# A change to a kernel

A Trainium2 kernel in raw Bass. Each change is traced through the code before it is run; then its result is given, and at the end why.

## The inputs

From the reference program:

~~~python
kernel_name = 'mk_decoder_preln_d1_seqx_r8_92bb44'
~~~

The reference program's inputs, by name, type and shape:

~~~text
x: float32 [8, 256, 256]
ctx_1024: float32 [8, 64, 128]
mask_BxS2_bf1: bool [8, 64]
L0_attn_weight_qkv: float32 [3072, 256]
L0_attn_weight_proj: float32 [256, 2048]
L0_xattn_Wq: float32 [256, 2048]
L0_xattn_Wk: float32 [128, 1024]
L0_xattn_Wv: float32 [128, 1024]
L0_xattn_Wo: float32 [2048, 256]
L0_ffn_gate_kernel: float32 [256, 8]
L0_ffn_w0_kernel: float32 [8, 256, 512]
L0_ffn_w1_kernel: float32 [8, 256, 512]
L0_ffn_wo_kernel: float32 [8, 512, 256]
~~~

## The kernel

This version passes the check below. Parts that the changes do not touch are left out, as marked.

~~~python
import math
from contextlib import ExitStack
import concourse.bass as bass
from concourse import mybir
F32 = mybir.dt.float32
F32R = mybir.dt.float32r
BF16 = mybir.dt.bfloat16
I32 = mybir.dt.int32
U8 = mybir.dt.uint8
ALU = mybir.AluOpType
ACT = mybir.ActivationFunctionType
AX_X = mybir.AxisListType.X
P = 128
EPS = 1e-5
NEG = -1e30
# ... lines 16 to 24 left out
def keep_busy(pe, out, square, times):
    for _ in range(times):
        pe.matmul(out, square, square, start=True, stop=True, skip_group_check=True)
# ... lines 28 to 33 left out
class Banks:
# ... lines 35 to 42 left out
    def count(self, name):
        return self.at[name][1]
def self_attention(nc, cm, w_qkv, w_proj):
    S, HID, NT, D, HC = cm.S, cm.HID, cm.NT, P, cm.HC
    NH = w_proj.shape[1]
    NKV = (w_qkv.shape[2] // D - NH) // 2
    QPG = NH // NKV
    PAIRS, TP, TT = cm.PAIRS, cm.TP, cm.TT
    SCALE = float(D) ** -0.5
    UNITS = 2 * NH
    GROUPS = UNITS // QPG
    ALL = PAIRS * UNITS
    CW = P + 2 * P
    AFTER = 9
    LAG = 3
    x_all, ident, bank = cm.x_all, cm.ident, cm.bank
    hole, wide, high_end = cm.Room(cm, "a", cm.Z_AT, cm.KEEP_AT), cm.Room(cm, "a", cm.W_AT + 16384, cm.WO_AT), \
        cm.Room(cm, "a", cm.WO_AT + 4096, cm.END)
    def sem(name):
        return cm.sems.enter_context(nc.semaphore("a_" + name))
    nobody = hole.tile("nobody", [P, cm.ROW])
    causal = hole.tile("causal", [P, CW])
    prob = hole.tile("prob", [P, 3, CW])
    negmax = hole.tile("negmax", [P, 4, 2])
    rowsum = hole.tile("rowsum", [P, 4, 2])
    rinv = hole.tile("rinv", [P, 4, 2])
# ... lines 69 to 108 left out
    masked_ready, exp_done = sem("masked_ready"), sem("exp_done")
    rinv_ready, prob_ready = sem("rinv_ready"), sem("prob_ready")
    y_full, x_updated = [sem("y_full0"), sem("y_full1")], [sem("x_updated0"), sem("x_updated1")]
    first = [(("xt", 0, 0), "q"), (("xt", 0, 1), "t"), (("k", 0, 0), "o0"), (("q", 0, 0, 0), "o1"),
             (("q", 0, 0, 1), "y0"), (("q", 0, 0, 2), "q")]
# ... lines 114 to 186 left out
    def attention_sync(sp):
        sp.dma_start(x_all[:, 0:TT, :], x_v[:, 0:TT, :]).then_inc(x_loaded, 16)
        for n in PIECES:
            sp.dma_start(staged[n], view[n]).then_inc(w_loaded[n], 16)
        sp.dma_start(x_all[:, TT:, :], x_v[:, TT:, :]).then_inc(x_rest_loaded, 16)
# ... lines 192 to 197 left out
        sp.dma_start(cm.out[NT * P:, :], nobody[:, 0:HID]).then_inc(cm.cleared, 16)
        last = ("xt", PAIRS - 1, 1)
        sp.wait_ge(full[banks.bank(last)], banks.count(last))
        cm.load_cross_keys(sp)
    def attention_gpsimd(pool):
        pool.memset(ident[:], 0.0).then_inc(ident_made, 1)
# ... lines 204 to 209 left out
        for at in (0, 2 * P):
            pool.affine_select(out=causal[:, at:at + P], in_=causal[:, at:at + P], compare_op=ALU.is_ge,
                               fill=NEG, base=0, pattern=[[-1, P]], channel_multiplier=1)\
# ... lines 213 to 222 left out
        for s in range(2, ALL + 2):
            u = s - 2
            pool.wait_ge(rinv_ready, u + 1)
            for i, (a, b) in enumerate(((0, P), (P, CW))):
                pool.tensor_tensor(prob[:, u % 3, a:b], prob[:, u % 3, a:b],
                                   rinv[:, u % 4, i:i + 1].to_broadcast([P, b - a]), ALU.mult)\
                    .then_inc(prob_ready, 1)
            if s % UNITS == 14 and s // UNITS + 1 < PAIRS:
                power(s // UNITS + 1)
    def attention_scalar(act, tail):
        def high(name):
            n = banks.bank(name)
            dst, width = dst_of(name)
            src = bank[n][:, 0:width]
            if name[0] == "q":
                src = by_block(name)[:, :, 1, :]
            elif len(dst.hi.shape) == 3:
                src = src.rearrange("p (a b) -> p a b", a=dst.hi.shape[1])
            act.wait_ge(full[n], banks.count(name))
            act.activation(dst.hi, src, ACT.Copy).then_inc(half[n], 1)
            if name[0] in ("q", "k"):
                act.activation(first_block(name), by_block(name)[:, :, 0, :], ACT.Copy).then_inc(half[n], 1)
        def split_hi(n):
            act.wait_ge(w_loaded[n], 16)
            act.activation(part[n].hi, staged[n], ACT.Copy).then_inc(w_hi, 1)
        def exponential(u):
            act.wait_ge(masked_ready, 2 * (u + 1))
            if u >= 3:
                act.wait_ge(full["t"], banks.count(("t", u - 3)))
            for i, (a, b) in enumerate(((0, P), (P, CW))):
                act.activation(prob[:, u % 3, a:b], masked[:, u % 2, a:b], ACT.Exp, scale=-1.0,
                               bias=negmax[:, u % 4, i:i + 1],
                               accum_out=rowsum[:, u % 4, i:i + 1]).then_inc(exp_done, 1)
# ... lines 256 to 279 left out
    def attention_vector(dve, tail):
        def low(name):
            n = banks.bank(name)
            dst, width = dst_of(name)
            src = bank[n][:, 0:width]
            if name[0] == "q":
                src = by_block(name)[:, :, 1, :]
            elif len(dst.lo.shape) == 3:
                src = src.rearrange("p (a b) -> p a b", a=dst.lo.shape[1])
            dve.wait_ge(half[n], halves(n, name))
            dve.tensor_tensor(dst.lo, src, dst.hi.bitcast(F32), ALU.subtract).then_inc(free[n], 1)
# ... lines 291 to 294 left out
        def stats(p, t):
            dve.bn_stats(ln_stats[:, t, :], x_all[:, p * TT + t, :]).then_inc(stats_done, 1)
# ... lines 297 to 302 left out
        def normalize(p, t):
            dve.wait_ge(rstd_ready, p + 1)
            dve.tensor_scalar(xn[:, t, :], x_all[:, p * TT + t, :], ln_mv[:, t, 0:1], ln_rstd[:, t:t + 1],
                              ALU.subtract, ALU.mult).then_inc(xn_ready, 1)
        def invert(u):
            dve.wait_ge(exp_done, 2 * (u + 1))
            dve.reciprocal(rinv[:, u % 4, :], rowsum[:, u % 4, :]).then_inc(rinv_ready, 1)
        def residual(p, b):
            dve.wait_ge(y_full[b], p + 1)
            xt = x_all[:, p * TT + 2 * b:p * TT + 2 * b + 2, :]
            dve.tensor_tensor(xt, bank[("y0", "y1")[b]][:].rearrange("p (t k) -> p t k", t=2), xt, ALU.add)\
                .then_inc(x_updated[b], 1)
# ... lines 315 to 329 left out
        for s in range(STEPS):
# ... lines 331 to 335 left out
            if s < ALL:
                n = banks.bank(("s", s))
                dve.wait_ge(full[n], banks.count(("s", s)))
# ... lines 339 to 366 left out
    def attention_tensor(pe, tail):
        def wait_free(name):
            n, count = banks.at[name]
# ... lines 370 to 374 left out
            else:
                pe.wait_ge(free[n], count - 1)
        def copied(name):
            n, count = banks.at[name]
            pe.wait_ge(free[n], count)
        def fill(name):
            what, p = name[0], name[1]
            n = banks.bank(name)
            wait_free(name)
            if what == "xt":
                for t in range(TT):
                    ins = pe.transpose(bank[n][:, t * P:(t + 1) * P], xn[:, t, name[2] * P:(name[2] + 1) * P],
                                       ident[:])
            elif what == "v":
                t = name[2]
                for c in range(HC):
                    ins = mm3(pe, bank[n][:], xnT[:, c, t * P:(t + 1) * P], WqkvT[:, c, V_AT:Q_AT],
                              c == 0, c == HC - 1)
            else:
                col = K_AT + name[2] * D if what == "k" else Q_AT + (QPG * name[2] + name[3]) * D
                for c in range(HC):
                    ins = mm3(pe, bank[n][:], WqkvT[:, c, col:col + D], xnT[:, c, :], c == 0, c == HC - 1)
            ins.then_inc(full[n], 1)
        def scores(u):
            p, g, b, i = unit(u)
            n = banks.bank(("s", u))
            wait_free(("s", u))
            if b == 0:
                copied(("q", p, g, i))
                if i == 0:
                    copied(("k", p, g))
            pe.matmul(bank[n][:, 0:P], q_first[:, i, b, :], k_first[:, g, b, :], start=True, stop=True,
                      skip_group_check=True)
            mm3(pe, bank[n][:, P:CW], qT[:, i, b, :], kT[:, g, b * S:b * S + S], True, True).then_inc(full[n], 1)
        def transposes(u):
            pe.wait_ge(prob_ready, 2 * (u + 1))
            wait_free(("t", u))
            for j in range(3):
                ins = pe.transpose(bank["t"][:, j * P:(j + 1) * P], prob[:, u % 3, j * P:(j + 1) * P], ident[:])
            ins.then_inc(full["t"], 1)
# ... lines 415 to 488 left out
    def projected(eng):
        last = max((s for s in range(ALL) if fill_at(s)))
        eng.wait_ge(full[banks.bank(fill_at(last))], banks.count(fill_at(last)))
    def transposed(eng):
        eng.wait_ge(full["t"], banks.count(("t", ALL - 1)))
    def summed(eng):
        eng.wait_ge(full["o1"], banks.count(("o", GROUPS * PAIRS - 1, 1)))
# ... lines 496 to 501 left out
        self.at, self.last, self.counts = {}, {}, {}
# ... lines 503 to 506 left out
        self.last[bank] = name
# ... lines 508 to 525 left out
def cross_and_experts(nc, cm, mask, Wq, Wk, Wv, Wo, gate, w0, w1, we):
    HID, NT, HC, PAIRS, TP, TT, S = cm.HID, cm.NT, cm.HC, cm.PAIRS, cm.TP, cm.TT, cm.S
    D = P
    S2 = mask.shape[1]
    NH = Wq.shape[1]
    NG = Wk.shape[1] // D
    KP = 2 * S2
    SCALE = float(D) ** -0.5
# ... lines 534 to 536 left out
    x_all, ident, bank, slots, out = cm.x_all, cm.ident, cm.bank, cm.slots, cm.out
# ... lines 538 to 540 left out
    ROW = cm.ROW
# ... lines 542 to 549 left out
    GROUPS = [(p * TT, TT) for p in range(PAIRS - 1)] + [(NT - TT, TT // 2), (NT - TT // 2, TT // 2)]
    GL = len(GROUPS) - 1
    group_of = {first + i: g for g, (first, n) in enumerate(GROUPS) for i in range(n)}
    def sem(name):
        return cm.sems.enter_context(nc.semaphore("b_" + name))
# ... lines 555 to 563 left out
    early = room(wo_room.at, wo_room.at + NG * KP * 4)
# ... lines 565 to 572 left out
    prob = room(cm.PROB_AT, cm.END).tile("prob", [P, 2, NH * S2])
    small = room(cm.SMALL_AT, cm.W_AT)
    bias_at = small.at
    bias = small.tile("bias", [P, PAIRS * KP], F32R)
# ... lines 577 to 579 left out
    rinv = small.tile("rinv", [P, 2, NH])
# ... lines 581 to 588 left out
    g_rstd = small.tile("g_rstd", [P, TT])
    g_shift = small.tile("g_shift", [P, TT])
    gate_w = small.tile("gate", [P, HC, E])
# ... lines 592 to 614 left out
    packed = [(zone_z, None), (zone_x, None), (zone_z, zone_y),
              (zone_x[:, 0:2, :], zone_x[:, 2:4, :]), (zone_n[:, 0:2, :], zone_n[:, 2:4, :])]
    rowsT_at = [cm.X_AT, cm.X_AT + pair_bytes, cm.XN_AT, cm.XN_AT, cm.PROB_AT + 64]
    rowsT = [room(at, cm.END).tile("rowsT%d" % g, [P, HC, n * P])
             for g, (at, (_, n)) in enumerate(zip(rowsT_at, GROUPS))]
# ... lines 620 to 622 left out
    before = late.tile("before", [P, E, E])
# ... lines 624 to 638 left out
    W_all = room(cm.W_AT, cm.WO_AT).tile("W", [P, 2 * E, 2, HC * MLP], F32R)
    W = Split(W_all[:, :, 0, :], W_all[:, :, 1, :])
    We = room(cm.WO_AT, cm.PT_HI_AT).tile("We", [P, E, MC, HID])
    rows = room(cm.Z_AT, cm.SMALL_AT).tile("rows", [P, ROWBUFS, ROW])
    loop = room(cm.PT_HI_AT, cm.XN_AT)
    xT = loop.split("xT", [P, 2, HC, P])
    y = loop.tile("y", [P, 2, HID])
# ... lines 646 to 651 left out
    free = {n: sem("free_" + n) for n in bank if n != "y0"}
    wo_loaded, wv_loaded, gate_loaded = sem("wo_loaded"), sem("wv_loaded"), sem("gate_loaded")
    consts = sem("consts")
    mask_ready, share_ready = sem("mask_ready"), sem("share_ready")
    ctx_masked = sem("ctx_masked")
# ... lines 657 to 662 stand in the diff
    g_shift_ready, rows_packed, rows_again = sem("g_shift_ready"), sem("rows_packed"), sem("rows_again")
    x_stored, ids_ready = sem("x_stored"), sem("ids_ready")
    routed, taken_ready, gap_ready, gap_exp = sem("routed"), sem("taken_ready"), sem("gap_ready"), sem("gap_exp")
    first_weight, second_weight, pos_ready = sem("first_weight"), sem("second_weight"), sem("pos_ready")
    sofar_ready = sem("sofar_ready")
    scattered = [sem("scattered%d" % g) for g in range(len(GROUPS))]
# ... lines 669 to 677 left out
    H0_BANKS, H1_BANKS, XT_BANK, IT_BANK, Y_BANK = ("q", "t"), ("s0", "s1"), "o0", "o1", "y0"
# ... lines 679 to 682 left out
    start = [("v", 0, 0), ("v", 0, 1)] + [("vw", 0, g) for g in range(3)] + \
            [("xt", 0, c) for c in range(HC)] + [("vw", 0, g) for g in range(3, NG)]
    def fills_at(p, t, part):
        fills = []
        if p + 1 < PAIRS:
            fills = [(name[0], p + 1) + name[1:] for name in {
                (0, 0): [], (0, 1): [], (1, 0): [("k", 0), ("v", 0)], (1, 1): [("k", 1), ("v", 1)],
                (2, 0): [("vw", g) for g in range(2)], (2, 1): [("vw", g) for g in range(2, NG // 2)],
                (3, 0): [("xt", c) for c in range(HC)] + [("m", i) for i in range(3)],
# ... lines 692 to 694 left out
        if 1 <= p < PAIRS and (t, part) == (2, 0):
            fills = [("rt", p - 1, c) for c in range(HC)] + fills
        if 1 <= p < PAIRS and (t, part) == ((3, 0) if p + 1 < PAIRS else (2, 1)):
            fills = [("gate", p - 1, 0)] + fills
# ... lines 699 to 708 left out
    def fills_first(p, t):
        return p + 1 < PAIRS or (p, t) == (PAIRS - 1, 0)
    def early_fills(p, t):
        return [name for part in range(2) for name in fills_at(p, t, part) if name[0] not in ("rt", "rank")]
    def late_fills(p, t):
        return [name for part in range(2) for name in fills_at(p, t, part) if name[0] in ("rt", "rank")]
    def packs_at(p, t):
        return p - 1 if 1 <= p < PAIRS and t == 1 else GL - 1 if (p, t) == (PAIRS - 1, 3) else None
# ... lines 717 to 720 left out
    def places_at(p, t):
        if 2 <= p < PAIRS and t == 0:
            return p - 2
        return GL - 2 if (p, t) == (PAIRS - 1, 3) else None
    def second_at(p, t):
        return p - 2 if 2 <= p < PAIRS and t == 2 else None
    def again_by(g):
        return sum(n for (_, n), (_, b) in zip(GROUPS[:g + 1], packed) if b is not None)
    def earlier_tile(p, t, by):
        q = p * TT + t - by
        return divmod(q, TT) if 0 <= q < PAIRS * TT else None
    SLOTS = [(p, t) for p in range(PAIRS) for t in range(TT)] + [(PAIRS, 0), (PAIRS, 1)]
# ... lines 733 to 782 left out
    def count(q, j, c=0):
        return j + c if q is None else q * UNROLL + (j + c)
    def wait(eng, sem, q, j, c):
        if q is not None or j + c > 0:
            eng.wait_ge(sem, count(q, j, c))
# ... lines 788 to 800 left out
    with nc.Block() as block:
        @block.sync
        def _(sp):
# ... lines 804 to 808 left out
            sp.dma_start(gate_w[:], gate.rearrange("(c p) e -> p c e", p=P)).then_inc(gate_loaded, 16)
# ... lines 810 to 829 left out
            sp.wait_ge(shifted, 2 * NT)
# ... lines 831 to 834 left out
            sp.wait_ge(x_stored, 16 * GL)
# ... lines 836 to 850 left out
        def _(pool):
# ... lines 852 to 859 left out
            def group_power(g):
                n = GROUPS[g][1]
                if g > 0:
                    pool.wait_ge(rows_packed, sum(m for _, m in GROUPS[:g]))
                pool.wait_ge(g_var_ready, g + 1)
                pool.tensor_tensor(g_rstd[:, 0:n], g_var[:, 0:n], minus_half[:, 0:n], ALU.pow).then_inc(g_rstd_ready, 1)
            def store_x(g):
# ... lines 867 to 870 left out
                pool.dma_start(out[first * P:(first + n) * P, :].rearrange("(t p) k -> p t k", p=P),
                              x_all[:, first:first + n, :]).then_inc(x_stored, 16)
            def ids(g):
# ... lines 874 to 876 left out
                if g == 1:
                    pool.wait_ge(full[order.bank(("gate", 0, 0))], order.full(("gate", 0, 0)))
                if g == 2:
                    pool.wait_ge(scattered[0], 16 * 2 * TT)
                    pool.wait_ge(full[order.bank(("gate", 1, 0))], order.full(("gate", 1, 0)))
                if g == GL - 1:
                    pool.wait_ge(scattered[1], 16 * 2 * TT)
                if g == GL:
                    for last in (("t", PAIRS - 1, TT - 2, 1), ("gate", GL - 1, 0)):
                        pool.wait_ge(full[order.bank(last)], order.full(last))
# ... lines 887 to 891 left out
            def scatter(g, k, of=None):
                first, n = GROUPS[g]
                if k == 0:
                    pool.wait_ge(pos_ready, g + 1)
                    pool.wait_ge(ids_ready, ids_by[g])
                    pool.wait_ge(first_weight, g + 1)
                    pool.wait_ge(rows_packed, first + n)
                else:
                    pool.wait_ge(second_weight, g + 1)
                    if packed[g][1] is not None:
                        pool.wait_ge(rows_again, again_by(g))
                rows_of = packed[g][k] if packed[g][k] is not None else packed[g][0]
                for t in of or range(n):
                    pool.indirect_dma_start(slots[:, :], bass.IndirectOffsetOnAxis(pos_i[:, g, k, t:t + 1], 0),
                                            rows_of[:, t, :], None).then_inc(scattered[g], 16)
# ... lines 907 to 911 left out
            pool.affine_select(earlier[:], ones[:], pattern=[[1, P]], base=-1, channel_multiplier=-1,
                               compare_op=ALU.is_ge, fill=0.0).then_inc(consts, 1)
            ids(0)
            for p, t in SLOTS:
# ... lines 916 to 926 left out
                              allow_small_or_imprecise_dtypes=True).then_inc(late_consts, 1)
                    pool.iota(steps_of[:], pattern=[[0, E], [P, NT]], base=0, channel_multiplier=0,
                              allow_small_or_imprecise_dtypes=True).then_inc(late_consts, 1)
                    pool.wait_ge(late_consts, 3)
                    pool.memset(steps_of[:, :, 0:1], -1.0).then_inc(late_consts, 1)
# ... lines 932 to 947 stand in the diff
            scatter(GL - 2, 1, range(0, 3))
            ids(GL)
            group_power(GL)
            scatter(GL - 2, 1, range(3, TT))
            for g in (GL - 1, GL):
                for k in range(2):
                    scatter(g, k)
            store_x(GL)
            pool.wait_ge(x_stored, 16 * len(GROUPS))
# ... lines 957 to 963 left out
        def _(act):
            def high(name):
                n, who = order.bank(name), order.who(name)
                if who == "dve":
                    return
                dst, src = dst_of(name)
                if name[0] == "rt" and name[1] < 2 and name[2] == 0:
                    act.wait_ge(x_stored, 16 * (name[1] + 1))
                if name[0] == "gate" and name[1] > 0:
                    act.wait_ge(taken_ready, name[1])
                if name == ("v", 0, 0):
                    act.wait_ge(mask_ready, 2)
                    act.wait_ge(share_ready, 1)
                act.wait_ge(full[n], order.full(name))
                act.activation(dst.hi if who == "both" else dst, src, ACT.Copy)\
                    .then_inc(half[n] if who == "both" else free[n], 1)
            def pack(g):
                first, n = GROUPS[g]
                if g == 0:
                    act.wait_ge(cm.cleared, 32)
                if g == 2:
                    act.wait_ge(scattered[0], 16 * 2 * TT)
# ... lines 986 to 996 stand in the diff
                    act.wait_ge(rows_packed, first + i + 1)
                    act.activation(packed[g][1][:, i, 0:HID], packed[g][0][:, i, 0:HID], ACT.Copy).then_inc(rows_again, 1)
            def exp_gap(g):
                n = GROUPS[g][1]
                act.wait_ge(gap_ready, g + 1)
                act.activation(gap[:, 0:n], gap[:, 0:n], ACT.Exp).then_inc(gap_exp, 1)
            def split_hi(*of):
                for i in of:
                    act.wait_ge(w_loaded[i // 2], 32)
                    act.activation(W.hi[:, i, :], W.lo[:, i, :].bitcast(F32), ACT.Copy).then_inc(w_hi, 1)
            def tile_highs(p, t):
                if earlier_tile(p, t, 1):
                    for j in range(2):
                        high(("t",) + tuple(earlier_tile(p, t, 1)) + (j,))
            def tail_highs(s):
                for name in tail.get(s, []):
                    high(name)
            cm.attention_scalar(act, tail_highs)
            act.wait_ge(consts, 2)
# ... lines 1016 to 1055 stand in the diff
                if j == 0 and q is None:
                    copy_hi(None, 0)
                act.wait_ge(h0_full, count(q, j, 1))
                act.activation(sil[:, j % 2, :], bank[H0_BANKS[j % 2]][:], ACT.Silu).then_inc(silu_done, 1)
                if q is not None or j > 0:
# ... lines 1061 to 1063 left out
                if q is None and 2 * j + 6 < 2 * E:
                    split_hi(2 * j + 6, 2 * j + 7)
            def copy_it(q, j):
                act.wait_ge(it_full, count(q, j, 1))
                act.activation(interT[:, j % 2, :, :].rearrange("p c n -> p (c n)"), bank[IT_BANK][:], ACT.Copy)\
                    .then_inc(it_copied, 1)
            def copy_hi(q, j):
                act.wait_ge(xt_full, count(q, j, 1))
                act.activation(xT.hi[:, j % 2, :, :].rearrange("p c n -> p (c n)"), bank[XT_BANK][:, 0:HC * P],
# ... lines 1073 to 1076 left out
        def _(dve):
            step = Steps()
            def low(name):
                n = order.bank(name)
                if order.who(name) == "both":
                    dst, src = dst_of(name)
                    dve.wait_ge(half[n], order.half(name))
                    dve.tensor_tensor(dst.lo, src, dst.hi.bitcast(F32), ALU.subtract).then_inc(free[n], 1)
# ... lines 1085 to 1089 left out
            def tile(p, t):
                return x_all[:, p * TT + t, :]
# ... lines 1092 to 1100 left out
            def normalize(p):
                dve.wait_ge(rstd_ready, p + 1)
                for t in range(TT):
                    dve.tensor_scalar(xn[:, t, :], tile(p, t), ln_mv[:, t, 0:1], ln_rstd[:, t:t + 1],
                                      ALU.subtract, ALU.mult).then_inc(xn_ready, 1)
            def softmax_shift(p, t):
                q, heads = p * TT + t, NH // 2
                for j in range(2):
                    n = order.bank(("s", p, t, j))
                    dve.wait_ge(full[n], order.full(("s", p, t, j)))
                    dve.tensor_reduce(rowmax[:, t % 2, j * heads:(j + 1) * heads],
                                      bank[n][:].rearrange("p (h s) -> p h s", s=S2), AX_X, ALU.max)\
                        .then_inc(max_ready, 1)
                if earlier_tile(p, t, 2):
                    for j in range(2):
                        at = ("t",) + tuple(earlier_tile(p, t, 2)) + (j,)
                        dve.wait_ge(full[order.bank(at)], order.full(at))
                for j in range(2):
                    n = order.bank(("s", p, t, j))
                    dve.wait_ge(max_ready, 2 * q + j + 1)
                    dve.tensor_tensor(
                        prob[:, t % 2, j * HALF:(j + 1) * HALF].rearrange("p (h s) -> p h s", s=S2),
                        bank[n][:].rearrange("p (h s) -> p h s", s=S2),
                        rowmax[:, t % 2, j * heads:(j + 1) * heads].unsqueeze(2).to_broadcast([P, heads, S2]),
                        ALU.subtract).then_inc(shifted, 1)
            def softmax_sum(p, t):
                q = p * TT + t
                dve.wait_ge(exp_done, q + 1)
                dve.tensor_reduce(rowsum[:, t % 2, :], prob[:, t % 2, :].rearrange("p (h s) -> p h s", s=S2),
# ... lines 1130 to 1135 stand in the diff
                dve.tensor_tensor(tile(p, t), bank[n][:, 0:HID], tile(p, t), ALU.add).then_inc(y_added, 1)
            def group_stats(p, t):
                q = p * TT + t
                g = group_of[q]
                first, n = GROUPS[g]
                dve.wait_ge(y_added, q + 1)
                dve.bn_stats(g_stats[:, q - first, :], tile(p, t)).then_inc(g_stats_done, 1)
                if q == first + n - 1:
                    dve.wait_ge(g_stats_done, 2 * first + n)
                    for i in range(n):
                        dve.bn_aggr(g_mv[:, i, :], g_stats[:, i, :]).then_inc(g_stats_done, 1)
                    dve.wait_ge(g_stats_done, 2 * (first + n))
                    dve.tensor_scalar(g_var[:, 0:n], g_mv[:, 0:n, 1], EPS, None, ALU.add).then_inc(g_var_ready, 1)
            def group_shift(g):
                n = GROUPS[g][1]
                dve.wait_ge(g_rstd_ready, g + 1)
                dve.scalar_tensor_tensor(g_shift[:, 0:n], g_mv[:, 0:n, 0], -1.0, g_rstd[:, 0:n], ALU.mult, ALU.mult)\
                    .then_inc(g_shift_ready, 1)
            def pack(g):
                first, n = GROUPS[g]
                dve.wait_ge(g_rstd_ready, g + 1)
                for i in range(n):
                    dve.tensor_scalar(packed[g][0][:, i, 0:HID], x_all[:, first + i, :], g_mv[:, i, 0:1],
                                      g_rstd[:, i:i + 1], ALU.subtract, ALU.mult).then_inc(rows_packed, 1)
            def pick_two(g):
                first, n = GROUPS[g]
                hot, lg, wk_ = onehot[:, :, 0:n, :], logits[:, 0:n, :], work[:, 0:n, :]
                def wide(a):
                    return a.unsqueeze(2).to_broadcast([P, n, E])
                at = ("gate", g, 0)
# ... lines 1166 to 1188 left out
            def place_rows(g):
# ... lines 1190 to 1195 left out
                dve.wait_ge(full[order.bank(("rank", g, 0))], order.full(("rank", g, 0)))
                dve.scalar_tensor_tensor(slot, experts[:, 0:n, :], float(REGION),
                                         b[:, 0:n * E].rearrange("p (t e) -> p t e", e=E),
                                         ALU.mult, ALU.add).then_inc(placed, 1)
                dve.wait_ge(routed, step.n)
                dve.reciprocal(packed[g][0][:, :, WEIGHT], gap_plus[:, 0:n]).then_inc(first_weight, 1)
                dve.wait_ge(placed, order.free(("rank", g, 0)))
# ... lines 1203 to 1224 left out
            def weigh_again(g):
                dve.wait_ge(scattered[g], 16 * TT)
                dve.tensor_copy(packed[g][0][:, :, WEIGHT], second[:]).then_inc(second_weight, 1)
            def tile_table():
# ... lines 1229 to 1231 left out
                dve.wait_ge(x_stored, 16 * (GL - 1))
# ... lines 1233 to 1245 left out
                dve.scalar_tensor_tensor(base[:], experts[:, 0, :], float(REGION // P), start_of[:], ALU.mult, ALU.subtract)\
                    .then_inc(routed, step.one())
                by_tile = numbers[:].unsqueeze(2).to_broadcast([P, TILES, E])
                dve.tensor_tensor(begun[:], start_of[:].unsqueeze(1).to_broadcast([P, TILES, E]), by_tile, ALU.is_le)\
                    .then_inc(routed, step.one())
                dve.wait_ge(routed, step.n)
                dve.tensor_tensor(passed[:], end_of[:].unsqueeze(1).to_broadcast([P, TILES, E]), by_tile, ALU.is_le)\
                    .then_inc(routed, step.one())
                dve.tensor_tensor(place[:], base[:].unsqueeze(1).to_broadcast([P, TILES, E]), by_tile, ALU.add)\
# ... lines 1255 to 1260 left out
                dve.scalar_tensor_tensor(place[:], place[:], float(-EMPTY // P), begun[:], ALU.add, ALU.mult)\
# ... lines 1262 to 1265 left out
                dve.tensor_scalar(row_of[:], row_f[:], float(P), float(EMPTY), ALU.mult, ALU.add).then_inc(table_ready, 1)
            def tile_lows(p, t):
                if earlier_tile(p, t, 1):
                    for j in range(2):
                        low(("t",) + tuple(earlier_tile(p, t, 1)) + (j,))
            def tail_lows(s):
                if s == MASK_AT:
# ... lines 1273 to 1275 left out
                    dve.tensor_tensor(ctxT[:], ctxT[:], keep[:], ALU.mult).then_inc(ctx_masked, 1)
                for name in tail.get(s, []):
                    low(name)
            cm.attention_vector(dve, tail_lows)
            layer_norm_stats(0)
            mean_and_variance(0)
            dve.tensor_scalar(bias[:], keep[:], -1.0, -NEG, ALU.add, ALU.mult).then_inc(mask_ready, 1)
# ... lines 1283 to 1330 stand in the diff
                        mean_and_variance(p + 1)
                    if t == 1:
                        normalize(p + 1)
                if places_at(p, t) is not None:
# ... lines 1335 to 1340 stand in the diff
            place_rows(GL)
            tile_table()
            dve.wait_ge(table_ready, 2)
            split_lo(0, 1, 2, 3, 4, 5)
            def copy_lo(q, j):
                dve.wait_ge(xt_hi, count(q, j, 1))
                dve.tensor_tensor(xT.lo[:, j % 2, :, :].rearrange("p c n -> p (c n)"), bank[XT_BANK][:, 0:HC * P],
                                  xT.hi[:, j % 2, :, :].rearrange("p c n -> p (c n)").bitcast(F32),
                                  ALU.subtract).then_inc(xt_lo, 1)
            def copy_y(q, j):
                dve.wait_ge(y_full, count(q, j, 1))
                wait_added(dve, q, j, -1)
                dve.tensor_scalar(y[:, j % 2, :], bank[Y_BANK][:, 0:HID], rows[:, j % ROWBUFS, WEIGHT:WEIGHT + 1],
                                  None, ALU.mult).then_inc(y_copied, 1)
            def run(q, j):
# ... lines 1356 to 1359 left out
                dve.wait_ge(h1_full, count(q, j, 1))
                dve.wait_ge(silu_done, count(q, j, 1))
                dve.tensor_tensor(inter[:, j % 2, :], bank[H1_BANKS[j % 2]][:], sil[:, j % 2, :], ALU.mult)\
# ... lines 1363 to 1370 left out
        def _(pe):
            def wait_free(name):
# ... lines 1373 to 1375 left out
                elif prior[0] == "s":
                    pe.wait_ge(shifted, 2 * (prior[1] * TT + prior[2]) + prior[3] + 1)
# ... lines 1378 to 1383 left out
            def fill(name):
# ... lines 1385 to 1428 left out
            def transpose_rows(g, i, b):
                first, n = GROUPS[g]
                pe.wait_ge(rows_packed, first + n)
# ... lines 1432 to 1447 left out
            def ranks(g, b):
# ... lines 1449 to 1454 left out
                if g > 0:
                    pe.wait_ge(sofar_ready, g)
                    pe.matmul(b[:, 0:n * E].rearrange("p (t e) -> p t e", e=E), ones[:],
                              sofar[:].unsqueeze(1).to_broadcast([P, n, E]), start=False, stop=False,
# ... lines 1459 to 1463 left out
            def counts(b):
                first, n = GROUPS[GL]
# ... lines 1466 to 1470 left out
            def scores(p, t):
                if (p, t) == (0, 0):
                    pe.wait_ge(mask_ready, 2)
                    pe.wait_ge(share_ready, 1)
                if t == 0:
                    for c in range(HC):
                        copied(("xt", p, c))
                    for i in range(NM):
                        copied(("m", p, i))
                b = t // 2
                for j in range(2):
                    n = order.bank(("s", p, t, j))
                    wait_free(("s", p, t, j))
                    for c in range(HC):
                        mm3(pe, bank[n][:], xnT[:, c, t * P:(t + 1) * P],
                            M[:, c, b, 8 * j:8 * j + 8, :].view("p h s -> p (h s)"), c == 0, False)
                    at = p * KP + b * S2
                    masked = bias[:, at:at + S2].unsqueeze(1).to_broadcast([P, NH // 2, S2])
# ... lines 1489 to 1495 stand in the diff
                    for i in range(4):
                        at = (4 * j + i) * P
                        ins = pe.transpose(bank[n][:, i * P:(i + 1) * P], prob[:, t % 2, at:at + P], ident[:])
                    ins.then_inc(full[n], 1)
            def outputs(p, t):
                b = t // 2
                n = order.bank(("y", p, t))
                wait_free(("y", p, t))
                for j in range(2):
                    copied(("t", p, t, j))
                if t == 0:
                    for g in range(NG):
                        copied(("vw", p, g))
                for j in range(NJ):
                    ins = mm3(pe, bank[n][:, 0:HID], pT[:, t % 2, j, :], VW[p % 2][:, j, b, :], j == 0, j == NJ - 1)
                ins.then_inc(full[n], 1)
            def tail_fills(s):
                for name in tail.get(s, []):
                    if name == ("k", 0, 0):
                        pe.wait_ge(ctx_masked, 1)
                    fill(name)
# ... lines 1517 to 1546 stand in the diff
                pe.wait_ge(rows_loaded[j % ROWBUFS], 16 * n if q is None else q * 16 + 16 * n)
                wait(pe, xt_lo, q, j, 0)
                for c in range(HC):
                    ins = pe.transpose(bank[XT_BANK][:, c * P:(c + 1) * P], rows[:, j % ROWBUFS, c * P:(c + 1) * P],
                                       ident[:])
                ins.then_inc(xt_full, 1)
            def expert(q, j):
                return pe.value_load(expert_of[0:1, bass.ds(count(q, j), 1)], min_val=0, max_val=E - 1)
            def hidden(q, j, e, half_of, banks, done):
                for c in range(HC):
                    w = Split(*[a[:, bass.ds(e * 2 + half_of, 1), c * MLP:(c + 1) * MLP]
                                .rearrange("p a n -> p (a n)") for a in (W.hi, W.lo)])
                    ins = mm3(pe, bank[banks[j % 2]][:], xT[:, j % 2, c, :], w, c == 0, c == HC - 1)
                ins.then_inc(done, 1)
            def it(q, j):
                pe.wait_ge(inter_done, count(q, j, 1))
                for m in range(MC):
                    ins = pe.transpose(bank[IT_BANK][:, m * P:(m + 1) * P], inter[:, j % 2, m * P:(m + 1) * P],
                                       ident[:])
                ins.then_inc(it_full, 1)
            def outputs_of(q, j, e):
                pe.wait_ge(it_copied, count(q, j, 1))
                wait(pe, y_copied, q, j, 0)
                for m in range(MC):
                    w = We[:, bass.ds(e, 1), m, :].rearrange("p a n -> p (a n)")
                    ins = pe.matmul(bank[Y_BANK][:, 0:HID], interT[:, j % 2, m, :], w,
# ... lines 1573 to 1581 left out
            def run(q, j):
                e = held_expert(q, j)
                pe.wait_ge(xt_lo, count(q, j, 1))
# ... lines 1585 to 1617 left out
def decoder_layer(nc, x, ctx_in, mask, w_qkv, w_proj, Wq, Wk, Wv, Wo, gate, w0, w1, wo, out):
# ... lines 1619 to 1621 left out
    cm.B, cm.S, cm.HID = x.shape
    cm.HC = cm.HID // P
    cm.NT = cm.B * cm.S // P
    cm.PAIRS = cm.B // 2
    cm.TP = 2 * cm.S
    cm.TT = cm.TP // P
    cm.ROW = cm.HID + 2
    E, tokens = w0.shape[0], cm.NT * P
    packed = cm.TT * cm.ROW * 4
# ... lines 1631 to 1642 left out
    with ExitStack() as ctx:
        cm.sems = ctx
        cm.bank = {n: ctx.enter_context(nc.psum_tensor("bank_" + n, [P, 512], F32))
                   for n in ("q", "t", "s0", "s1", "o0", "o1", "y0", "y1")}
        cm.x_all = Room(cm, "x", cm.X_AT, cm.IDENT_AT).tile("all", [P, cm.NT, cm.HID])
        cm.ident = Room(cm, "x", cm.IDENT_AT, cm.CTX_AT).tile("ident", [P, P])
        cm.slots = nc.dram_tensor("slots", [E * tokens + P, cm.ROW], F32).ap()
# ... lines 1650 to 1704 left out
~~~

## The check

Each version is built for the chip and then run in the instruction-level simulator with its race detector on. The run must end, and the outputs must be finite and agree with the reference within bounds. A version can fail by a data race, a semaphore race, a deadlock, NaN or inf, wrong values, a read of memory that it has not written, or a refusal by the build. The simulator fills memory that was never written with NaN and refuses most reads of bytes that still belong to an earlier tile.

## Change 1, to the kernel above

~~~diff
--- before.py
+++ after.py
@@ -657,6 +657,7 @@
     stats_done, var_ready, rstd_ready, xn_ready = sem("stats_done"), sem("var_ready"), sem("rstd_ready"), sem("xn_ready")
     max_ready, shifted, exp_done = sem("max_ready"), sem("shifted"), sem("exp_done")
     sum_ready, rinv_ready, prob_ready = sem("sum_ready"), sem("rinv_ready"), sem("prob_ready")
+    last_prob_ready = sem("last_prob_ready")
     y_done = full["y0"]
     y_added = sem("y_added")
     g_stats_done, g_var_ready, g_rstd_ready = sem("g_stats_done"), sem("g_var_ready"), sem("g_rstd_ready")
@@ -932,16 +933,17 @@
                 elif packs_at(p, t) is not None:
                     if packs_at(p, t) == GL - 1:
                         ids(GL - 1)
+                        scatter(GL - 2, 0)
                     group_power(packs_at(p, t))
                     store_x(packs_at(p, t))
-                if p < PAIRS:
+                if p < PAIRS and (p, t) != (PAIRS - 1, 3):
                     pool.wait_ge(rinv_ready, q + 1)
                     pr = prob[:, t % 2, :].rearrange("p (h s) -> p h s", s=S2)
                     pool.tensor_tensor(pr, pr, rinv[:, t % 2, :].unsqueeze(2).to_broadcast([P, NH, S2]), ALU.mult)\
                         .then_inc(prob_ready, 1)
                 if t == 0 and p + 1 < PAIRS:
                     power(p + 1)
-                if places_at(p, t) is not None:
+                if places_at(p, t) is not None and places_at(p, t) < GL - 2:
                     scatter(places_at(p, t), 0)
                 if second_at(p, t) is not None:
                     scatter(second_at(p, t), 1)
@@ -986,11 +988,14 @@
                 if g == 3:
                     act.wait_ge(scattered[1], 16 * 2 * TT)
                 act.wait_ge(g_shift_ready, g + 1)
-                for rows_of, done in zip(packed[g], (rows_packed, rows_again)):
-                    if rows_of is not None:
-                        for i in range(n):
-                            act.activation(rows_of[:, i, 0:HID], x_all[:, first + i, :], ACT.Identity,
-                                           scale=g_rstd[:, i:i + 1], bias=g_shift[:, i:i + 1]).then_inc(done, 1)
+                for i in range(n):
+                    act.activation(packed[g][0][:, i, 0:HID], x_all[:, first + i, :], ACT.Identity,
+                                   scale=g_rstd[:, i:i + 1], bias=g_shift[:, i:i + 1]).then_inc(rows_packed, 1)
+            def pack_second(g):
+                first, n = GROUPS[g]
+                for i in range(n):
+                    act.activation(packed[g][1][:, i, 0:HID], x_all[:, first + i, :], ACT.Identity,
+                                   scale=g_rstd[:, i:i + 1], bias=g_shift[:, i:i + 1]).then_inc(rows_again, 1)
             def pack_again(g):
                 first, n = GROUPS[g]
                 for i in range(n):
@@ -1016,40 +1021,41 @@
             act.activation(share_r[:], share[:], ACT.Copy).then_inc(share_ready, 1)
             for name in start:
                 high(name)
-            for p, t in SLOTS:
-                if (p, t) == (PAIRS - 1, 2):
-                    for name in fills_at(p, t, 0):
-                        high(name)
-                    tile_highs(p, t)
+            def exponential(p, t):
+                act.wait_ge(shifted, 2 * (p * TT + t + 1))
+                act.activation(prob[:, t % 2, :], prob[:, t % 2, :], ACT.Exp, scale=SCALE).then_inc(exp_done, 1)
+            for p, t in SLOTS[:-4]:
                 early = early_fills(p, t) if fills_first(p, t) else []
                 for name in early[:4 if t == 1 else 2]:
                     high(name)
-                if p < PAIRS:
-                    act.wait_ge(shifted, 2 * (p * TT + t + 1))
-                    act.activation(prob[:, t % 2, :], prob[:, t % 2, :], ACT.Exp, scale=SCALE).then_inc(exp_done, 1)
+                exponential(p, t)
                 if places_at(p, t) is not None:
                     exp_gap(places_at(p, t))
-                if (p, t) == (PAIRS, 1):
-                    exp_gap(GL - 1)
-                    pack_again(GL)
-                if fills_first(p, t):
-                    for name in early[4 if t == 1 else 2:] + late_fills(p, t):
-                        high(name)
-                    tile_highs(p, t)
-                else:
-                    if (p, t) != (PAIRS - 1, 2):
-                        for name in fills_at(p, t, 0):
-                            high(name)
-                        if t < 3:
-                            tile_highs(p, t)
-                    for name in fills_at(p, t, 1):
-                        high(name)
-                    if t == 3:
-                        tile_highs(p, t)
+                for name in early[4 if t == 1 else 2:] + late_fills(p, t):
+                    high(name)
+                tile_highs(p, t)
                 if packs_at(p, t) is not None:
                     pack(packs_at(p, t))
-                if (p, t) == (PAIRS, 0):
-                    split_hi(0, 1)
+            last = PAIRS - 1
+            exponential(last, 2)
+            for c in range(HC):
+                high(("rt", GL - 2, c))
+            tile_highs(last, 2)
+            high(("gate", GL - 2, 0))
+            pack_second(GL - 2)
+            tile_highs(last, 3)
+            exp_gap(GL - 2)
+            exponential(last, 3)
+            split_hi(0, 1)
+            tile_highs(PAIRS, 0)
+            pack(GL - 1)
+            high(("rt", GL - 1, 0))
+            pack_second(GL - 1)
+            high(("gate", GL - 1, 0))
+            exp_gap(GL - 1)
+            pack_again(GL)
+            high(("rt", GL, 0))
+            high(("gate", GL, 0))
             exp_gap(GL)
             split_hi(2, 3, 4, 5)
             def run(q, j):
@@ -1130,6 +1136,11 @@
                                   AX_X, ALU.add).then_inc(sum_ready, 1)
                 dve.wait_ge(sum_ready, q + 1)
                 dve.reciprocal(rinv[:, t % 2, :], rowsum[:, t % 2, :]).then_inc(rinv_ready, 1)
+                if (p, t) == (PAIRS - 1, 3):
+                    dve.wait_ge(rinv_ready, q + 1)
+                    pr = prob[:, t % 2, :].rearrange("p (h s) -> p h s", s=S2)
+                    dve.tensor_tensor(pr, pr, rinv[:, t % 2, :].unsqueeze(2).to_broadcast([P, NH, S2]), ALU.mult)\
+                        .then_inc(last_prob_ready, 1)
             def residual(p, t):
                 n = order.bank(("y", p, t))
                 dve.wait_ge(full[n], order.full(("y", p, t)))
@@ -1283,48 +1294,25 @@
             normalize(0)
             for name in start:
                 low(name)
-            for p, t in SLOTS:
-                if p < PAIRS:
-                    softmax_shift(p, t)
-                if fills_first(p, t):
-                    early = early_fills(p, t)
-                    for name in early[:4]:
-                        low(name)
-                    softmax_sum(p, t)
-                    if second_at(p, t) is not None:
-                        weigh_again(second_at(p, t))
-                    for name in early[4:]:
-                        low(name)
-                    if earlier_tile(p, t, 2):
-                        residual(*earlier_tile(p, t, 2))
-                        group_stats(*earlier_tile(p, t, 2))
-                    tile_lows(p, t)
-                    if packs_at(p, t) is not None:
-                        group_shift(packs_at(p, t))
-                else:
-                    if earlier_tile(p, t, 2):
-                        residual(*earlier_tile(p, t, 2))
-                        group_stats(*earlier_tile(p, t, 2))
-                    if p < PAIRS:
-                        if t < 3:
-                            softmax_sum(p, t)
-                        if second_at(p, t) is not None:
-                            weigh_again(second_at(p, t))
-                        for name in fills_at(p, t, 0):
-                            low(name)
-                        if (p, t) == (PAIRS - 1, 3):
-                            tile_lows(p, t)
-                        if t == 3:
-                            softmax_sum(p, t)
-                    if t < 3:
-                        tile_lows(p, t)
-                    if packs_at(p, t) is not None:
-                        group_shift(packs_at(p, t))
-                    if p < PAIRS:
-                        for name in fills_at(p, t, 1):
-                            low(name)
-                    if t == 3 and p < PAIRS - 1:
-                        tile_lows(p, t)
+            for p, t in SLOTS[:-3]:
+                softmax_shift(p, t)
+                early = early_fills(p, t) if fills_first(p, t) else []
+                if not fills_first(p, t):
+                    residual(*earlier_tile(p, t, 2))
+                    group_stats(*earlier_tile(p, t, 2))
+                for name in early[:4]:
+                    low(name)
+                softmax_sum(p, t)
+                if second_at(p, t) is not None:
+                    weigh_again(second_at(p, t))
+                for name in early[4:]:
+                    low(name)
+                if fills_first(p, t) and earlier_tile(p, t, 2):
+                    residual(*earlier_tile(p, t, 2))
+                    group_stats(*earlier_tile(p, t, 2))
+                tile_lows(p, t)
+                if packs_at(p, t) is not None:
+                    group_shift(packs_at(p, t))
                 if p + 1 < PAIRS:
                     if t == 0:
                         layer_norm_stats(p + 1)
@@ -1335,6 +1323,20 @@
                     place_rows(places_at(p, t))
                 if picks_at(p, t) is not None:
                     pick_two(picks_at(p, t))
+            last = PAIRS - 1
+            softmax_shift(last, 3)
+            place_rows(GL - 2)
+            tile_lows(last, 3)
+            softmax_sum(last, 3)
+            residual(last, 1)
+            group_stats(last, 1)
+            tile_lows(PAIRS, 0)
+            group_shift(GL - 1)
+            residual(last, 2)
+            group_stats(last, 2)
+            residual(last, 3)
+            group_stats(last, 3)
+            pick_two(GL - 1)
             pack(GL)
             place_rows(GL - 1)
             pick_two(GL)
@@ -1489,7 +1491,10 @@
                     pe.matmul(bank[n][:].rearrange("p (h s) -> p h s", s=S2), share_r[:], masked,
                               start=False, stop=True, skip_group_check=True).then_inc(full[n], 1)
             def transposes(p, t):
-                pe.wait_ge(prob_ready, p * TT + t + 1)
+                if (p, t) == (PAIRS - 1, 3):
+                    pe.wait_ge(last_prob_ready, 1)
+                else:
+                    pe.wait_ge(prob_ready, p * TT + t + 1)
                 for j in range(2):
                     n = order.bank(("t", p, t, j))
                     wait_free(("t", p, t, j))
@@ -1517,30 +1522,36 @@
             cm.attention_tensor(pe, tail_fills)
             for name in start:
                 fill(name)
-            for p, t in SLOTS:
-                if p < PAIRS:
-                    scores(p, t)
+            for p, t in SLOTS[:-3]:
+                scores(p, t)
                 if fills_first(p, t):
                     for name in early_fills(p, t):
                         fill(name)
                 if earlier_tile(p, t, 2):
                     outputs(*earlier_tile(p, t, 2))
-                if fills_first(p, t):
-                    for name in late_fills(p, t):
-                        fill(name)
-                    if earlier_tile(p, t, 1):
-                        transposes(*earlier_tile(p, t, 1))
-                else:
-                    for name in fills_at(p, t, 0):
-                        fill(name)
-                    if t < 3 and earlier_tile(p, t, 1):
-                        transposes(*earlier_tile(p, t, 1))
-                    if (p, t) == (PAIRS, 1):
-                        keep_busy(pe, bank[IT_BANK][:, 0:P], ident[:], 16)
+                for name in late_fills(p, t) if fills_first(p, t) else fills_at(p, t, 0):
+                    fill(name)
+                if earlier_tile(p, t, 1):
+                    transposes(*earlier_tile(p, t, 1))
+                if not fills_first(p, t):
                     for name in fills_at(p, t, 1):
                         fill(name)
-                    if t == 3:
-                        transposes(*earlier_tile(p, t, 1))
+            last = PAIRS - 1
+            transposes(last, 2)
+            scores(last, 3)
+            fill(("rank", GL - 2, 0))
+            outputs(last, 1)
+            outputs(last, 2)
+            transposes(last, 3)
+            fill(("rt", GL - 1, 0))
+            outputs(last, 3)
+            fill(("gate", GL - 1, 0))
+            fill(("rank", GL - 1, 0))
+            keep_busy(pe, bank[IT_BANK][:, 0:P], ident[:], 8)
+            fill(("rt", GL, 0))
+            fill(("gate", GL, 0))
+            fill(("rank", GL, 0))
+            fill(("count", GL, 0))
             keep_busy(pe, bank[IT_BANK][:, 0:P], ident[:], 44)
             def xt(q, j):
                 n = j // ROWBUFS + 1
~~~

### Trace

1. The hunks in order:
- Semaphore `last_prob_ready` is added.
- Pool: `scatter(GL - 2, 0)` moves ahead of `group_power(GL - 1)`, and the prob multiply of the last tile is dropped.
- ACT: `pack` writes only `packed[g][0]`, and `pack_second` writes `packed[g][1]`. The loop stops after (3,1) and a hand-written tail follows.
- DVE: it takes over the last prob multiply, the loop stops after (3,2), and a tail follows.
- PE: `transposes` of the last tile waits on `last_prob_ready`, the loop stops after (3,2), and a tail follows with `keep_busy` 8.

2. Sizes. `packed` has five entries and tiles t run 0..3, so PAIRS=4, TT=4, NT=16. GROUPS are (0,4),(4,4),(8,4),(12,2),(14,2), with GL=4. SLOTS has 18 entries; `[:-4]` ends at (3,1) and `[:-3]` at (3,2).

3. Is the moved prob multiply ordered? On DVE, `softmax_sum(3,3)` waits `exp_done` 16, reduces, waits `sum_ready` 16, writes rinv[1], waits `rinv_ready` 16, multiplies prob[:,1] in place and increments `last_prob_ready` to 1. PE waits for 1. rinv[1] was last read by Pool for tile (3,1); `softmax_shift(3,3)` waited for full t(3,1), which followed that multiply. All operands are SBUF F32, legal on DVE. Pool no longer supplies `prob_ready` 16, and the printed `transposes` no longer asks for it. Closed.

4. Can the middle of the tail deadlock? PE `transposes(3,2)` needs `prob_ready` 15 (Pool at (3,2)) and t(3,1) copied (ACT `tile_highs(3,2)`, DVE loop). Then scores(3,3), rank 2, outputs(3,1). DVE: shift(3,3), `place_rows(2)` (needs rank 2 and probably the gap exponential). ACT reaches `exp_gap(2)` after t(3,2), whose transposes precede on PE. ACT `exponential(3,3)` needs `shifted` 32, given before `place_rows(2)`. No cycle in these.

5. Pool at (3,3): `ids(3)` needs `scattered[1]` at 128, from scatters issued by (3,2). `scatter(2, 0)` needs `pos_ready` 3 and `rows_packed` 12; `place_rows(2)` and `pack(2)` provide them without `group_power(3)`. Then `g_var_ready` 4 comes from `group_stats(3,1)`, after `residual(3,1)` and outputs(3,1). It closes.

6. Later in the tail: PE outputs(3,2) needs `y_added` 14; transposes(3,3) needs `last_prob_ready`; ACT copies t(3,3); DVE `group_shift(3)` follows with `g_rstd_ready` 4; ACT `pack(3)` raises `rows_packed` to 14; PE rt 3 follows. outputs(3,3) needs `y_added` 15 from `residual(3,2)`, next on DVE. ACT `split_hi(0, 1)` now precedes t(3,3) and waits `w_loaded[0]`; the load's waits are partly left out. Even `x_stored` 64 would be reachable without it. The bank plan is left out too, so bank order is not judged.

7. `pack_second(g)` is now separated from `pack(g)`, yet reads `scale=g_rstd[:, i:i + 1], bias=g_shift[:, i:i + 1]`. Who rewrites them? `g_rstd` is one tile [P, TT]; `group_power(g)` writes columns 0:n. Its guards are `rows_packed` for the earlier groups and `g_var_ready` g+1. Neither counts `rows_again`.

8. For g=2: may `group_power(3)` overwrite columns 0:2 while `pack_second(2)` reads? ACT order is `pack_second(2)`, then t(3,2) highs. DVE `tile_lows(3,3)` waits for half of t(3,2), and only afterwards issues `group_stats(3,1)`, giving `g_var_ready` 4. The Trainium skill's PSUM page gives ScalarE's queue as strict FIFO, so those highs follow the pack. This one is ordered. `g_shift` is rewritten later still, by `group_shift(3)`.

9. For g=3: ACT order is `pack(GL - 1)`, `high(("rt", 3, 0))`, `pack_second(3)`, `high(("gate", 3, 0))`. The overwriter is `group_power(4)`, writing g_rstd[:, 0:2], the very columns `pack_second(3)` reads for i=0,1. Pool runs first `scatter(2, 1, 0..2)`, with `again_by(2)` = 4, met by `pack_second(2)` alone. Next `ids(4)`, waiting full t(3,2) and full gate 3. Then `rows_packed` 14, met by `pack(3)`. Then `g_var_ready` 5.

10. Does full gate 3 cover `pack_second(3)`? Gate 3 is a PE fill consuming rowsT[3], copied by `high(("rt", 3, 0))`, which precedes `pack_second(3)` on ACT. The full count rises on PE; only the later ACT copy of gate 3 follows the second pack. So it does not cover it. In the earlier version `pack(3)` wrote both copies before rt 3 was copied, so the same gate wait did order the reads.

11. Does `g_var_ready` 5 cover it? It comes from DVE `group_stats(3,3)` after `residual(3,3)`, after full y(3,3) from outputs(3,3). That needs t(3,3) copied and `y_added` 15. DVE waits on no ACT work after the t(3,3) highs before this; `pick_two(3)` comes later. So no chain covers it. A few lines of `ids` are left out; the printed waits give none on `rows_again` 6.

12. Remaining places. x_all tiles 12 and 13 read by `pack_second(3)` are only read by `store_x(3)`. Scatters of group 3 wait `again_by(3)` = 6. g_mv for group 4 is rewritten after `group_shift(3)` on DVE. `keep_busy` targets o1, whose earlier occupant is not printed.

13. Forecast: the deciding fault is ACT reading g_rstd[:, 0:2] in `pack_second(GL - 1)` against Pool writing it in `group_power(GL)`, with no printed wait between them. A missing order is reported by the race detector whether or not the values suffer. A bank-plan mismatch remains possible but unshown, and ranks below it.

Verdict before the run: it fails with a data race (chance of passing: 14 in 100).

### Result

The version failed with a data race.

~~~text
RaceCondition: Single-core race (core 0)
WRITE(b_g_rstd_117) without proper synchronization with prior op READ(b_g_rstd_117) which is Activation instruction #813, but this WRITE is only synchronized with Activation instructions through #812.
Prior Instruction I-2888 : ACT Activation out=[dt.float32@b_packed_x_137_set+516:[[1032, 128], [1, 256]]] in=[dt.float32@x_all_49_set+3072:[[4096, 128], [1, 256]], dt.float32@b_g_shift_118_set:[[4, 128], [1, 1]], dt.float32@b_g_rstd_117_set:[[4, 128], [1, 1]], 0] func=ActivationFunctionType.Identity  update:S[b_rows_again]++1
Current Instruction I-1110 :  PL TensorTensor wait:S[b_g_var_ready]>=5 out=[dt.float32@b_g_rstd_117_set:[[4, 128], [1, 2]]] in=[dt.float32@b_g_var_116_set:[[4, 128], [1, 2]], dt.float32@b_minus_half_113_set:[[4, 128], [1, 2]]] op=AluOpType.pow  update:S[b_g_rstd_ready]++1
~~~

## Trying a fix

Steps 9 to 11 found it. ACT #813 is the first activation of `pack_second(3)`, and the Pool write with `b_g_var_ready` >= 5 is `group_power(4)`. Pool must wait for `rows_again` 6, at the overwrite. Step 8's order for group 3 gets the same guard, 4.

~~~diff
--- before.py
+++ after.py
@@ -863,4 +863,6 @@
                 if g > 0:
                     pool.wait_ge(rows_packed, sum(m for _, m in GROUPS[:g]))
+                if g > 0 and packed[g - 1][1] is not None:
+                    pool.wait_ge(rows_again, again_by(g - 1))
                 pool.wait_ge(g_var_ready, g + 1)
                 pool.tensor_tensor(g_rstd[:, 0:n], g_var[:, 0:n], minus_half[:, 0:n], ALU.pow).then_inc(g_rstd_ready, 1)
~~~

`again_by(3)` is 4 + 2 = 6, reached by the last activation of `pack_second(3)`, so the overwrite follows every read. That pack needs nothing from `group_power(4)`, and only ACT raises `rows_again`, in order, so neither a deadlock nor a semaphore race should come. For group 3 the count 4 is already ordered. The remaining risk is a second fault in the rewritten tail, such as `keep_busy` on o1 or the unprinted bank plan. Chance of passing: 77 in 100.

The patched version passed the check.

The run confirms the patch in the simulator, and the patched version was not run on a chip. The wait for `rows_again` 6 before `group_power(4)` cures the fault and keeps the whole change. It gives up the overlap of that write with `pack_second(3)`. The wait for 4 before `group_power(3)` repeats an order that step 8 had already found, and no run tested it alone.

## Why change 1 failed

The deciding rule is that a buffer may be rewritten on one engine only after its earlier reads on another engine have finished; here it comes from the message.

In the kernel before change 1, `pack` wrote both copies before the rt copy, so the gate wait covered the reads.

The Trainium skill's overview page calls unsynchronised access a real hazard: on a chip a late ACT could scale the second copies with group 4's values. Not run.

The trace in hindsight. The forecast before the run was right. Steps 9 and 10 decided it, naming the buffer, both instructions and the gate wait that stops short.

Step 11 has one false clause: "DVE waits on no ACT work after the t(3,3) highs before this". The wait for full y(3,3) follows `outputs(last, 3)`, which PE issues after `fill(("rt", GL - 1, 0))`; that fill likely waits `rows_packed` 14 through `transpose_rows`, so the chain reaches `pack(3)`. It still stops before `pack_second(3)`.

Step 12 is too wide in "Scatters of group 3 wait `again_by(3)` = 6": only `scatter(3, 1)`, which reads the second copies, has that wait. `scatter(3, 0)` takes the branch for `k == 0`, which waits for `rows_packed` 14 instead. The verdict does not turn on this.

Step 6 on `w_loaded[0]` and the banks, and step 12 on `keep_busy`, rested on left-out lines. The pass of the patched version, which keeps those tails, settles these doubts for the simulator. Step 11's doubt about left-out lines of `ids` is settled by the message: none ordered #813.

To carry over. When a change moves part of a block later on its engine, list everything the moved instructions still read, and check that each overwriter's waits reach their new place rather than the part left behind.
